# A change to a kernel

A Trainium2 kernel in raw Bass. Each change is traced through the code before it is run; then its result is given, and at the end why.

## The inputs

From the reference program:

~~~python
kernel_name = 'mk_flamingo_gated_d2_seqx_r8_2ea24b'
~~~

The reference program's inputs, by name, type and shape:

~~~text
x: float32 [32, 56, 128]
ctx_768: float32 [32, 1500, 96]
g_xattn: float32 [2]
g_ffn: float32 [2]
L0_xattn_ln1_g: float32 [128]
L0_xattn_ln1_b: float32 [128]
L0_xattn_ln2_g: float32 [96]
L0_xattn_ln2_b: float32 [96]
L0_xattn_Wq: float32 [128, 128]
L0_xattn_bq: float32 [128]
L0_xattn_Wk: float32 [96, 128]
L0_xattn_bk: float32 [128]
L0_xattn_Wv: float32 [96, 128]
L0_xattn_bv: float32 [128]
L0_xattn_Wo: float32 [128, 128]
L0_xattn_bo: float32 [128]
L0_ffn_k0: bool [256, 512]
L0_ffn_k1: bool [512, 512]
L0_ffn_k2: bool [512, 128]
L0_ffn_s0: float32 []
L0_ffn_s1: float32 []
L0_ffn_s2: float32 []
L1_xattn_Wq: float32 [128, 1024]
L1_xattn_Wk: float32 [96, 1024]
L1_xattn_Wv: float32 [96, 1024]
L1_xattn_Wo: float32 [1024, 128]
L1_xattn_bo: float32 [128]
L1_ffn_gate_kernel: float32 [128, 16]
L1_ffn_gate_bias: float32 [16]
L1_ffn_w_gate: float32 [16, 128, 64]
L1_ffn_w_up: float32 [16, 128, 64]
L1_ffn_w_down: float32 [16, 64, 128]
L1_ffn_sw_gate: float32 [128, 128]
L1_ffn_sw_up: float32 [128, 128]
L1_ffn_sw_down: float32 [128, 128]
~~~

## The kernel

This version passes the check below. Parts that the changes do not touch are left out, as marked.

~~~python
import concourse.bass as bass
from concourse import mybir
from contextlib import ExitStack
def flamingo_two_layer_kernel(nc, a, out):
    fp32, bf16, fp16, u8 = mybir.dt.float32, mybir.dt.bfloat16, mybir.dt.float16, mybir.dt.uint8
    ALU = mybir.AluOpType
    ACT = mybir.ActivationFunctionType
    AX = mybir.AxisListType
    NB, S, D = a["x"].shape
    NK, C = a["ctx_768"].shape[1:]
    C1 = C + 1
    TOK = NB * S
    G = 4
    GT = TOK // G
    GB = NB // G
    J = 12
    DJ = 8
    KP = NK // J
    H, DH = 16, 64
    HH = H // 2
    HQ = HH * S
    E0 = a["L0_xattn_Wq"].shape[1]
    MT = 112
    NT = GT // MT
    KC = NK // 3
    FF = a["L0_ffn_k1"].shape[0]
    FT = FF // 128
    NE = a["L1_ffn_w_gate"].shape[0]
    ME = a["L1_ffn_w_gate"].shape[2]
    NP = NE // 2
    EPS = 1e-05
    NREC = 7
    NPART = 3
    NGATE = 29
    STORE_AT = 2
    NU = NE // 2 + 1
    FILL_AT = (4, 5, 11, 12)
    FILL_EVAC = (7, 8, 14, 15)
    LEAD = 3
    ROW_AT = 8
    AHEAD = 7
    REDUCE_AT = AHEAD + 1
    ORDER = [NP] + list(range(NP))
    UN = 2 * J
    NATW = C1 + 1
    ctx = ExitStack()
    with ctx:
        def sb(name, shape, dt=fp32):
            return ctx.enter_context(nc.sbuf_tensor(name, shape, dt))
        def sem(name):
            return ctx.enter_context(nc.semaphore(name))
        def wait(eng, s, value):
            if not isinstance(value, int) or value > 0:
                eng.wait_ge(s, value)
        ps = ctx.enter_context(nc.psum_tensor("ps", [128, 8, 512], fp32))
        def bank16(n, dt):
            return ps[:, n, :].bitcast(dt)
        AU = sb("AU", [128, NB, 2, HQ])
        AUhi = AU[:, :, :, :].bitcast(bf16)
        AUlo = AU[:, :, :, :].bitcast(fp16)
        AUflat = AU[:, :, :, :].rearrange("p b h q -> p (b h q)")
        xT = sb("xT", [128, TOK])
        rstd = sb("rstd", [MT, G, NT])
        xn = sb("xn", [128, TOK])
        work = sb("work", [128, 2 * J * C + 4 * (J * NATW // 2) + 4 * (J * 128 // 2) + 4 * HQ + 4 * (HQ // 2)])
        def carver(flat, at):
            pos = [at]
            def carve(words, dt=fp32, rows=128):
                v = flat[0:rows, pos[0]:pos[0] + words]
                pos[0] += words
                return v if dt == fp32 else v.bitcast(dt)
            return carve
# ... lines 73 to 78 left out
        P = [carve(HQ, rows=KP) for _ in range(4)]
# ... lines 80 to 97 left out
        SLOT = 2 * HQ
# ... lines 99 to 111 left out
        U0 = carve(TOK, rows=C + NPART)
# ... lines 113 to 119 left out
        xh = carve(TOK // 2, bf16)
        xl = carve(TOK // 2, fp16)
# ... lines 122 to 161 left out
        recip = xn[:, TOK - NB * 2 * HQ // 128:TOK]
        mx = sb("mx", [MT, NT, 3])
        mneg = sb("mneg", [MT, NT], bf16)
        mx0 = sb("mx0", [S, 3])
        mneg0 = sb("mneg0", [128, 1], bf16)
        names = """x_in w_in row_in w1_in w2_in const prep_pe prep_ev prep_misc gates
            ln_mean ln_xc ln_sq ln_var ln_ve ln_rs ln_bc ln_xn
            x1 q0 qT a0 a0hi a0lo
            stA smA rsA shA x2 x2s natA_hi natA_lo fillA fevA maxA redA negA mtA rowA qkA expA ploA pvA uA
            sumB invB sumD invD recB bcB unB oB oTB yB ybB xB xh xl h1 r1 hlo1 h2 r2 hlo2 h3 xB2 aq ahi alo zrow
            natC_hi natC_lo fillC fevC maxC redC negC mtC rowC qkC expC ploC pvC uC
            sel recD bcD unD yh ydD xD score lg ge gate cT cTs gt up th zg zu cw moe dn fin tr ev out_done""".split()
        s = {n: sem("s_" + n) for n in names}
        s_rawA = [sem(f"s_rawA{n}") for n in range(4)]
        s_rawC = [sem(f"s_rawC{n}") for n in range(2)]
        ctx_v = a["ctx_768"].rearrange("b (p j) c -> b p (j c)", j=J)
        cvec = lambda n: a[n].rearrange("(p a) -> p a", a=1)
        rvec = lambda n: a[n].rearrange("(a p) -> a p", a=1)
        loads = [
# ... lines 181 to 207 left out
        def cols_of(g):
            return slice(g * GT, g * GT + GT) if isinstance(g, int) else bass.ds(g * GT, GT)
        def later(b, n):
            return not isinstance(b, int) or b + n < NB
        def stage_a_items(eng, body):
            for b in range(4):
                body(b, b)
            with eng.Fori(1, NB // 4 - 1) as i:
                for k in range(4):
                    body(4 * i + k, k)
            for b in range(NB - 4, NB):
                body(b, b % 4)
        def parts_of(width):
            return xn[:, 0:NPART * width].rearrange("p (n k) -> p n k", n=NPART)
        def truncated(v):
            return v.bitcast(bf16)[:, 1::2]
        block = ctx.enter_context(nc.Block())
        @block.sync
        def _(eng):
            for n, (dst, src) in enumerate(loads):
                eng.dma_start(dst, src).then_inc(s["w_in"] if n else s["x_in"], 16)
            for dst, src in loads3:
                eng.dma_start(dst, src).then_inc(s["w2_in"], 16)
            def load_a(b, k):
                wait(eng, s["natA_lo"], b - 3)
                eng.dma_start(raw[k], ctx_v[b]).then_inc(s_rawA[k], 16)
            for b in range(4):
                load_a(b, b)
            with eng.Fori(1, NB // 4) as i:
                for k in range(4):
                    load_a(4 * i + k, k)
            def rows_of(t, n):
                return t[C + n:C + n + 1, :].rearrange("a (p k) -> a p k", p=128)
            eng.wait_ge(s["uA"], NB)
            eng.dma_start(recip[:, 0:TOK // 128], rows_of(U0, 0)).then_inc(s["sumB"], 16)
            eng.wait_ge(s["recB"], NREC)
            for n in range(NPART):
                eng.dma_start(rows_of(U0, n), parts_of(TOK // 128)[:, n, :]).then_inc(s["invB"], 16)
            def load_c(b, k):
                wait(eng, s["natC_lo"], b - 1)
                eng.dma_start(raw[k], ctx_v[b]).then_inc(s_rawC[k], 16)
            eng.wait_ge(s["natA_lo"], NB)
            load_c(0, 0)
            load_c(1, 1)
            with eng.Fori(1, NB // 2) as i:
                for k in range(2):
                    load_c(2 * i + k, k)
            eng.wait_ge(s["uC"], 2 * NB)
            eng.dma_start(recip[:, :], rows_of(AUflat, 0)).then_inc(s["sumD"], 16)
            eng.wait_ge(s["recD"], NREC)
            for n in range(NPART):
                eng.dma_start(rows_of(AUflat, n), parts_of(2 * NB * HQ // 128)[:, n, :]).then_inc(s["invD"], 16)
            out_v = out.rearrange("b s d -> (b s) d").rearrange("(g t p) d -> g p t d", t=NT, p=MT)
            with eng.Fori(0, G) as g:
                eng.wait_ge(s["ev"], g + 1)
                eng.dma_start(out_v[g], ost).then_inc(s["out_done"], 16)
            eng.wait_ge(s["out_done"], 16 * G)
        @block.gpsimd
        def _(eng):
            n = 0
            for t, v in ((ones, 1.0), (mean_w, 1.0 / D), (nhalf, -0.5)):
# ... lines 269 to 281 left out
            eng.memset(mneg0[:, :], 0.0).then_inc(s["const"], 1)
            eng.memset(A0_hi[:, TOK:TOK + 128], 0.0).then_inc(s["const"], 1)
            n += 1 + 1 + 12 + 2
            eng.wait_ge(s["const"], n)
# ... lines 286 to 293 left out
            def layer_norms(k):
                for g in range(G):
                    eng.wait_ge(s["ln_ve"], G * k + g + 1)
                    eng.tensor_tensor(rstd[:, g, :], rstd[:, g, :], nhalf[0:MT, :].to_broadcast([MT, NT]), ALU.pow)\
                       .then_inc(s["ln_rs"], 1)
            layer_norms(0)
            layer_norms(1)
            def rstd_a(b, k):
                eng.wait_ge(s["smA"], 7 * b + 7)
                v = sm[k % 2][:, 4, :]
                eng.tensor_tensor(v, v, nhalf[0:KP, :].to_broadcast([KP, J]), ALU.pow).then_inc(s["rsA"], 1)
            def low_part(b, k, hi, lo):
                src = raw[k].rearrange("p (j c) -> p j c", j=J)
                eng.wait_ge(hi, b + 1)
                eng.tensor_tensor(nat_lo[k][:, :, 0:C], src, nat_hi[k][:, :, 0:C], ALU.subtract)\
                   .then_inc(lo, 1)
            def low_a(b, k):
                low_part(b, k, s["natA_hi"], s["natA_lo"])
            def body_a(b, k):
                if later(b, 2):
                    low_a(b + 2, (k + 2) % 4)
                if later(b, 4):
                    rstd_a(b + 4, k)
            rstd_a(0, 0)
            rstd_a(1, 1)
            low_a(0, 0)
            rstd_a(2, 2)
            low_a(1, 1)
            rstd_a(3, 3)
            stage_a_items(eng, body_a)
            layer_norms(2)
            layer_norms(3)
            eng.wait_ge(s["ln_xn"], 4 * G)
            for g in range(G):
                eng.memset(AU[C:C1, g * GB:g * GB + GB, :, :].rearrange("p b h q -> p (b h q)"), 0.0)\
                   .then_inc(s["zrow"], 1)
            eng.wait_ge(s["zrow"], G)
            low_part(0, 0, s["natC_hi"], s["natC_lo"])
            low_part(1, 1, s["natC_hi"], s["natC_lo"])
            with eng.Fori(1, NB // 2) as i:
                for k in range(2):
                    low_part(2 * i + k, k, s["natC_hi"], s["natC_lo"])
            eng.wait_ge(s["pvC"], UN * NB)
            eng.memset(pairsel, 1.0).then_inc(s["sel"], 1)
            eng.wait_ge(s["sel"], 1)
            eng.affine_select(out=pairsel, in_=pairsel, compare_op=ALU.is_ge, fill=0.0,
                              base=0, pattern=[[-NPART, NE], [0, ME]], channel_multiplier=1)\
               .then_inc(s["sel"], 1)
# ... lines 342 to 348 left out
        def _(eng):
# ... lines 350 to 355 left out
            def layer_norms(k):
                for g in range(G):
                    eng.wait_ge(s["ln_xc"], G * k + g + 1)
                    eng.activation(sqv[:, cols_of(g)], xc[:, cols_of(g)], ACT.Square).then_inc(s["ln_sq"], 1)
# ... lines 360 to 365 left out
            for g in range(G):
                eng.wait_ge(s["a0"], g + 1)
                eng.activation(A0_hi[0:C1, cols_of(g)], ps[0:C1, g, 0:GT], ACT.Copy).then_inc(s["a0hi"], 1)
            def fill_evac(src_bank, q, k, sig):
                T, dt = (T_hi, bf16) if q < 2 else (T_lo, fp16)
                src = bank16(src_bank, dt)[0:C1, 0:6 * 128].rearrange("p (j k) -> p j k", j=6)
                eng.activation(T[k][0:C1, 6 * (q % 2):6 * (q % 2) + 6, 0:KP], src[:, :, 0:KP], ACT.Copy)\
                   .then_inc(sig, 1)
            def high_part(k, sig):
                eng.activation(nat_hi[k][:, :, 0:C], raw[k].rearrange("p (j c) -> p j c", j=J), ACT.Copy)\
                   .then_inc(sig, 1)
            def fill_a(b, k, quarters):
                for q in quarters:
                    eng.wait_ge(s["fillA"], 4 * b + q + 1)
                    fill_evac((4, 7)[q % 2], q, k % 2, s["fevA"])
            def normalise(b, k):
                eng.wait_ge(s["shA"], b + 1)
                v, src = sm[k % 2], raw[k].rearrange("p (j c) -> p j c", j=J)
                for j in range(DJ, J):
                    ins = eng.activation(src[:, j, :], src[:, j, :], ACT.Identity, bias=v[:, 5, j:j + 1],
                                         scale=v[:, 4, j:j + 1])
                ins.then_inc(s["x2s"], 1)
            def high_a(b, k):
                eng.wait_ge(s["x2"], b + 1)
                eng.wait_ge(s["x2s"], b + 1)
                high_part(k, s["natA_hi"])
            def body_a(b, k):
                for u in range(2):
                    eng.wait_ge(s["qkA"], 2 * b + u + 1)
                    wait(eng, s["pvA"], b - 1)
                    slot = 2 * (k % 2) + u
                    eng.activation(P[slot][:, 0:6 * S], ps[0:KP, u, 0:6 * S], ACT.Exp).then_inc(s["expA"], 1)
# ... lines 398 to 402 left out
                eng.wait_ge(s["pvA"], b + 1)
                eng.activation(U0[0:C1, bass.ds(b * S, S)], ps[0:C1, 3, 0:S], ACT.Copy).then_inc(s["uA"], 1)
                if later(b, 2):
                    fill_a(b + 2, (k + 2) % 4, (0, 1))
            normalise(0, 0)
            high_a(0, 0)
            normalise(1, 1)
            high_a(1, 1)
            fill_a(0, 0, (0, 1, 2, 3))
            fill_a(1, 1, (0, 1))
            stage_a_items(eng, body_a)
            for g in range(G):
                eng.wait_ge(s["oB"], g + 1)
                eng.activation(qT[:, cols_of(g)], ps[:, 4 + g, 0:GT], ACT.Identity, bias=bvA[:, :])\
                   .then_inc(s["oTB"], 1)
            for g in range(G):
                eng.wait_ge(s["yB"], g + 1)
                eng.activation(yb[:, cols_of(g)], ps[:, g, 0:GT], ACT.Identity, bias=bo0).then_inc(s["ybB"], 1)
            layer_norms(2)
            for g in range(G):
                eng.wait_ge(s["ln_xn"], 2 * G + g + 1)
                eng.activation(xh[:, cols_of(g)], xn[:, cols_of(g)], ACT.Copy).then_inc(s["xh"], 1)
            def relus(g, bank, tiles, done, sig, scale):
                for m in range(FT):
                    eng.wait_ge(done, FT * g + m + 1)
                    eng.activation(tiles[:, m, :], ps[:, bank + m, 0:GT], ACT.Relu, scale=scale).then_inc(sig, 1)
            relus(0, 0, hf[0], s["h1"], s["r1"], sx[:, 0:1])
            for g in range(G):
                if g >= 2:
                    eng.wait_ge(s["h3"], g - 1)
                relus(g, 4, hf[2 + g % 2], s["h2"], s["r2"], sx[:, 1:2])
                if g + 1 < G:
                    relus(g + 1, 0, hf[(g + 1) % 2], s["h1"], s["r1"], sx[:, 0:1])
            layer_norms(3)
            with eng.Fori(0, G) as g:
                for h in range(H):
                    eng.wait_ge(s["aq"], H * g + h + 1)
                    dst = AUhi[0:C, bass.ds(g * GB, GB), h // HH, (h % HH) * S:(h % HH) * S + S]
                    eng.activation(dst, ps[0:C, h % 8, 0:GT].rearrange("p (b q) -> p b q", b=GB), ACT.Copy)\
                       .then_inc(s["ahi"], 1)
            def u_evac(b, h):
                eng.wait_ge(s["pvC"], UN * b + J * (h + 1))
                eng.activation(AU[0:C1, b, h, :], ps[0:C1, 3 + h, 0:HQ], ACT.Copy).then_inc(s["uC"], 1)
            def high_c(b, k):
                eng.wait_ge(s_rawC[k], 16 * (b // 2) + 16 if isinstance(b, int) else b * 8 + (16 - 8 * k))
                wait(eng, s["pvC"], UN * (b - 1))
                high_part(k, s["natC_hi"])
            def body_c(b, k, first, last):
                for u in range(UN):
                    slot = u % 4
                    eng.wait_ge(s["qkC"], UN * b + u + 1)
                    wait(eng, s["pvC"], UN * b + u - 3)
                    eng.activation(P[slot][:, :], ps[0:KP, u % 3, 0:HQ], ACT.Exp).then_inc(s["expC"], 1)
                    if u == LEAD and not first:
                        u_evac(b - 1, 1)
                        if not last:
                            high_c(b + 1, 1 - k)
                    if u == J + LEAD:
                        u_evac(b, 0)
                    if u in FILL_EVAC and not last:
                        q = FILL_EVAC.index(u)
                        eng.wait_ge(s["fillC"], 4 * (b + 1) + q + 1)
                        fill_evac(7, q, 1 - k, s["fevC"])
            high_c(0, 0)
            high_c(1, 1)
            for q in range(4):
                eng.wait_ge(s["fillC"], q + 1)
                fill_evac(7, q, 0, s["fevC"])
            body_c(0, 0, True, False)
            with eng.Fori(0, NB // 2 - 1) as i:
                body_c(2 * i + 1, 1, False, False)
                body_c(2 * i + 2, 0, False, False)
            body_c(NB - 1, 1, False, True)
            u_evac(NB - 1, 1)
            with eng.Fori(0, G) as g:
                eng.wait_ge(s["yh"], H * g + H)
                eng.activation(ydm, ps[:, 4, 0:GT], ACT.Identity, bias=bo1).then_inc(s["ydD"], 1)
# ... lines 480 to 482 left out
            def store(g):
                eng.wait_ge(s["tr"], g + 1)
                eng.activation(ost, ps[0:MT, 6, :].rearrange("p (t d) -> p t d", t=NT), ACT.Copy)\
                   .then_inc(s["ev"], 1)
            def experts(g, first):
                for i in range(NU):
                    eng.wait_ge(s["gt"], NU * g + max(i, 1) + 1)
                    eng.activation(tnh[i % 2], ps[:, 3 * (i % 2), 0:GT], ACT.Tanh, scale=0.5)\
                       .then_inc(s["th"], 1)
                    if i == 1:
                        eng.wait_ge(s["cT"], g + 1)
                        eng.activation(combT, bank16(6, bf16)[0:NPART * NE, 0:GT], ACT.Copy).then_inc(s["cTs"], 1)
                    if i == STORE_AT + 1 and not first:
                        store(g - 1)
                if not first:
                    eng.wait_ge(s["out_done"], 16 * g)
# ... lines 499 to 503 left out
        def _(eng):
            ev = [0]
            def take():
                eng.wait_ge(s["prep_pe"], ev[0] + 1)
                ev[0] += 1
                return ps[:, ev[0] % 2, :]
# ... lines 510 to 545 left out
            def layer_norms(k, src, src_ready=None):
                for g in range(G):
                    eng.wait_ge(s["ln_mean"], G * k + g + 1)
                    eng.tensor_tensor(xc[:, cols_of(g)], src[:, cols_of(g)], ps[:, g, 0:GT], ALU.subtract)\
                       .then_inc(s["ln_xc"], 1)
                for g in range(G):
                    eng.wait_ge(s["ln_var"], G * k + g + 1)
                    eng.tensor_scalar(rstd[:, g, :], ps[0:MT, 4 + g, 0:NT], EPS, None, ALU.add)\
                       .then_inc(s["ln_ve"], 1)
                for g in range(G):
                    eng.wait_ge(s["ln_bc"], G * k + g + 1)
                    eng.tensor_tensor(xn[:, cols_of(g)], xc[:, cols_of(g)], ps[:, g, 0:GT], ALU.mult)\
                       .then_inc(s["ln_xn"], 1)
# ... lines 559 to 590 left out
            def normalise(b, k):
                eng.wait_ge(s["rsA"], b + 1)
                v, src = sm[k % 2], raw[k].rearrange("p (j c) -> p j c", j=J)
                eng.scalar_tensor_tensor(v[:, 5, :], v[:, 0, :], -1.0, v[:, 4, :], ALU.mult, ALU.mult)\
                   .then_inc(s["shA"], 1)
                for j in range(DJ):
                    ins = eng.tensor_scalar(src[:, j, :], src[:, j, :], v[:, 0, j:j + 1], v[:, 4, j:j + 1],
                                            ALU.subtract, ALU.mult)
                ins.then_inc(s["x2"], 1)
            def maxima_a(b):
                for c in range(3):
                    eng.wait_ge(s["maxA"], 3 * b + c + 1)
                    eng.tensor_reduce(mx0[:, c:c + 1], ps[0:S, 5 + c % 2, 0:KC], AX.X, ALU.max)\
                       .then_inc(s["redA"], 1)
                eng.wait_ge(s["redA"], 3 * b + 3)
                wait(eng, s["mtA"], b)
                eng.tensor_reduce(mneg0[0:S, :], mx0[:, :], AX.X, ALU.max, negate=True).then_inc(s["negA"], 1)
            def row_a(b):
                eng.wait_ge(s["mtA"], b + 1)
                row = A0_hi[C:C1, bass.ds(b * S, S)]
                eng.tensor_tensor(row, bank16(2, bf16)[0:1, 0:S], row, ALU.add).then_inc(s["rowA"], 1)
            def body_a(b, k):
# ... lines 613 to 615 left out
                for u in range(2):
                    slot = 2 * (k % 2) + u
                    eng.wait_ge(s["expA"], 2 * b + u + 1)
                    eng.tensor_tensor(P_lo[slot][:, 0:6 * S], P[slot][:, 0:6 * S],
                                      P[slot].bitcast(bf16)[:, 1:12 * S:2], ALU.subtract).then_inc(s["ploA"], 1)
                if later(b, 4):
                    stats(b + 4, k, range(J // 2, 3 * J // 4))
# ... lines 623 to 631 left out
            stats(1, 1, range(J))
            normalise(0, 0)
            stats(2, 2, range(J))
            normalise(1, 1)
            stats(3, 3, range(J))
            maxima_a(0)
            row_a(0)
            normalise(2, 2)
            stage_a_items(eng, body_a)
            def invert(width, ready, sig):
                r, parts = recip[:, 0:width], parts_of(width)
                eng.memset(parts, 0.0).then_inc(sig, 1)
                eng.wait_ge(ready, 16)
                eng.reciprocal(r, r).then_inc(sig, 1)
                for n in range(NPART):
                    eng.wait_ge(sig, 2 + 2 * n)
                    eng.tensor_copy(truncated(parts[:, n, :]), r).then_inc(sig, 1)
                    if n + 1 < NPART:
                        eng.wait_ge(sig, 3 + 2 * n)
                        eng.tensor_tensor(r, r, parts[:, n, :], ALU.subtract).then_inc(sig, 1)
            invert(TOK // 128, s["sumB"], s["recB"])
            for g in range(G):
                eng.wait_ge(s["bcB"], g + 1)
                eng.tensor_tensor(xc[0:C, cols_of(g)], U0[0:C, cols_of(g)], ps[0:C, g, 0:GT], ALU.mult)\
                   .then_inc(s["unB"], 1)
            for g in range(G):
                eng.wait_ge(s["ybB"], g + 1)
                eng.scalar_tensor_tensor(xT[:, cols_of(g)], yb[:, cols_of(g)], sc[:, 0:1], xT[:, cols_of(g)],
                                         ALU.mult, ALU.add).then_inc(s["xB"], 1)
            eng.wait_ge(s["xB"], G)
            layer_norms(2, xT)
            for g in range(G):
                eng.wait_ge(s["xh"], g + 1)
                eng.tensor_tensor(xl[:, cols_of(g)], xn[:, cols_of(g)], xh[:, cols_of(g)], ALU.subtract)\
                   .then_inc(s["xl"], 1)
            def low_parts(g, at, ready, sig):
                for m in range(FT):
                    eng.wait_ge(ready, FT * g + m + 1)
                    eng.tensor_tensor(hlo[at][:, m, :], hf[at][:, m, :], hf[at][:, m, :].bitcast(bf16)[:, 1:2 * GT:2],
                                      ALU.subtract).then_inc(sig, 1)
            low_parts(0, 0, s["r1"], s["hlo1"])
            for g in range(G):
                low_parts(g, 2 + g % 2, s["r2"], s["hlo2"])
                if g + 1 < G:
                    low_parts(g + 1, (g + 1) % 2, s["r1"], s["hlo1"])
                eng.wait_ge(s["h3"], g + 1)
                eng.scalar_tensor_tensor(xT[:, cols_of(g)], ps[:, 0, 0:GT], sx[:, 2:3], xT[:, cols_of(g)],
                                         ALU.mult, ALU.add).then_inc(s["xB2"], 1)
            eng.wait_ge(s["xB2"], G)
            layer_norms(3, xT)
            with eng.Fori(0, G) as g:
                for h in range(H):
                    eng.wait_ge(s["ahi"], H * g + h + 1)
                    at = (h % HH) * S
                    bs = bass.ds(g * GB, GB)
                    eng.tensor_tensor(AUlo[0:C, bs, h // HH, HQ + at:HQ + at + S],
                                      ps[0:C, h % 8, 0:GT].rearrange("p (b q) -> p b q", b=GB),
                                      AUhi[0:C, bs, h // HH, at:at + S], ALU.subtract).then_inc(s["alo"], 1)
            def maximum(b, n):
                t, c = n // 3 % NT, n % 3
                if n % J == 0:
                    wait(eng, s["negC"], 2 * b + n // J)
                eng.wait_ge(s["maxC"], UN * b + n + 1)
                eng.tensor_reduce(mx[:, t, c:c + 1], ps[0:MT, 5 + n % 2, 0:KC], AX.X, ALU.max)\
                   .then_inc(s["redC"], 1)
                if n % J == J - 1:
                    g = 2 * b + n // J
                    eng.wait_ge(s["redC"], UN * b + n + 1)
                    wait(eng, s["mtC"], g)
                    eng.tensor_reduce(mneg[:, :], mx[:, :, :], AX.X, ALU.max, negate=True).then_inc(s["negC"], 1)
            def row_c(b, h):
                eng.wait_ge(s["mtC"], 2 * b + h + 1)
                eng.tensor_copy(AUhi[C:C1, b, h, 0:HQ], bank16(7, bf16)[0:1, 0:HQ]).then_inc(s["rowC"], 1)
            def body_c(b, k, last):
                for u in range(UN):
                    slot = u % 4
                    eng.wait_ge(s["expC"], UN * b + u + 1)
                    eng.tensor_tensor(P_lo[slot][:, :], P[slot][:, :], P[slot].bitcast(bf16)[:, 1:2 * HQ:2],
                                      ALU.subtract).then_inc(s["ploC"], 1)
                    if u == ROW_AT:
                        row_c(b, 1)
                    if u == ROW_AT + J and not last:
                        row_c(b + 1, 0)
                    if u < REDUCE_AT:
                        maximum(b, UN - REDUCE_AT + u)
                    elif not last:
                        maximum(b + 1, u - REDUCE_AT)
            eng.wait_ge(s["zrow"], G)
            for n in range(UN - REDUCE_AT):
                maximum(0, n)
                if n == J - 1:
                    row_c(0, 0)
            body_c(0, 0, False)
# ... lines 725 to 728 left out
            def residual(g):
                eng.wait_ge(s["ydD"], g + 1)
                eng.scalar_tensor_tensor(xT[:, cols_of(g)], ydm, sc[:, 1:2], xT[:, cols_of(g)], ALU.mult, ALU.add)\
                   .then_inc(s["xD"], 1)
            def head_values(g, first):
                bs = bass.ds(g * GB, GB)
                for h in range(H):
                    at = (h % HH) * S
                    n = H * g + h
                    eng.wait_ge(s["bcD"], n + 1)
                    if h >= 4 or not first:
                        eng.wait_ge(s["yh"], n - 3)
                    eng.tensor_tensor(un[h % 4][0:C, :].rearrange("p (b q) -> p b q", b=GB),
                                      AU[0:C, bs, h // HH, at:at + S],
                                      ps[0:C, h % 4, 0:GT].rearrange("p (b q) -> p b q", b=GB), ALU.mult)\
                       .then_inc(s["unD"], 1)
                    if h == 2 and not first:
                        residual(g - 1)
            invert(2 * NB * HQ // 128, s["sumD"], s["recD"])
            head_values(0, True)
            with eng.Fori(1, G) as g:
                head_values(g, False)
            residual(G - 1)
            eng.wait_ge(s["xD"], G)
            layer_norms(4, xT)
            eng.wait_ge(s["ge"], 1)
            eng.tensor_scalar(gw["e1"], gw["e1"], 1.0, None, ALU.add).then_inc(s["score"], 1)
            eng.wait_ge(s["score"], 1)
            eng.reciprocal(gw["sc"], gw["e1"]).then_inc(s["score"], 1)
            eng.wait_ge(s["score"], 2)
            eng.tensor_tensor(gw["sfc"].rearrange("p (t e) -> p t e", e=NE),
# ... lines 760 to 763 left out
            def routing(g, step):
# ... lines 765 to 768 left out
                n = [(0, 5, 7, 12, 14, 16, 18, 20, 24)[step]]
                def done(ins):
                    n[0] += 1
                    ins.then_inc(s["gate"], 1)
                    eng.wait_ge(s["gate"], n0 + n[0])
                def pairs(v, k, m):
                    v = v.rearrange("p (k m) -> p k m", k=k)
                    sh = [MT, k, m, m]
                    gt, eq = (gw[x][:, 0:k * m * m].rearrange("p (k e j) -> p k e j", k=k, e=m) for x in ("gt", "eq"))
                    return v.unsqueeze(2).to_broadcast(sh), v.unsqueeze(3).to_broadcast(sh), gt, eq
                def compare(v, k, m):
                    other, own, gt, eq = pairs(v, k, m)
                    done(eng.tensor_tensor(gt, other, own, ALU.is_gt))
                    done(eng.tensor_tensor(eq, other, own, ALU.is_equal))
                def combine(v, k, m):
                    _, _, gt, eq = pairs(v, k, m)
                    low = lower[:, 0:m, 0:m].unsqueeze(1).to_broadcast([MT, k, m, m])
                    done(eng.tensor_tensor(eq, eq, low, ALU.mult))
                    done(eng.tensor_tensor(gt, gt, eq, ALU.add))
                def count(v, rank, k, m):
                    done(eng.tensor_reduce(rank.rearrange("p (k m) -> p k m", k=k), pairs(v, k, m)[2], AX.X, ALU.add))
# ... lines 790 to 857 left out
        def _(eng):
# ... lines 859 to 861 left out
            def give():
                n[0] += 1
                wait(eng, s["prep_ev"], n[0] - 2)
                return ps[:, n[0] % 2, :]
# ... lines 866 to 899 left out
            def layer_norms(k, src, ready, count):
                for g in range(G):
                    wait(eng, ready, count + g)
                    eng.matmul(ps[:, g, 0:GT], mean_w[:, :], src[:, cols_of(g)], start=True, stop=True)\
                       .then_inc(s["ln_mean"], 1)
                for g in range(G):
                    eng.wait_ge(s["ln_sq"], G * k + g + 1)
                    for t in range(NT):
                        at = GT * g + MT * t
                        mm = eng.matmul(ps[0:MT, 4 + g, t:t + 1], sqv[:, at:at + MT], mean_w[:, 0:1],
                                        start=True, stop=True)
                    mm.then_inc(s["ln_var"], 1)
                for g in range(G):
                    eng.wait_ge(s["ln_rs"], G * k + g + 1)
                    for t in range(NT):
                        mm = eng.matmul(ps[:, g, MT * t:MT * t + MT], rstd[:, g, t:t + 1].to_broadcast([MT, 128]),
                                        idf[0:MT, 0:MT], start=True, stop=True)
                    mm.then_inc(s["ln_bc"], 1)
# ... lines 918 to 927 left out
            def fill(dst_bank, q, k, sig):
                src, ident, dt = (nat_hi[k], idb, bf16) if q < 2 else (nat_lo[k], idh, fp16)
                dst = bank16(dst_bank, dt)
                for i in range(6):
                    mm = eng.transpose(dst[0:C1, 128 * i:128 * i + KP], src[:, 6 * (q % 2) + i, 0:C1],
                                       ident[0:KP, 0:KP])
                mm.then_inc(sig, 1)
            def scores(dst, T, j, hi, lo, sig):
                eng.matmul(dst, T_hi[T][0:C1, j, :], hi, start=True, stop=False)
                eng.matmul(dst, T_lo[T][0:C1, j, :], hi, start=False, stop=False)
                mm = eng.matmul(dst, T_hi[T][0:C1, j, :], lo, start=False, stop=True)
                if sig is not None:
                    mm.then_inc(sig, 1)
            def values(dst, k, j, slot, c0, width, sig):
                hi = P[slot].bitcast(bf16)[:, 2 * c0 + 1:2 * (c0 + width):2]
                eng.matmul(dst, nat_hi[k][:, j, 0:C1], hi, start=(j == 0), stop=False)
                eng.matmul(dst, nat_lo[k][:, j, 0:C1], hi, start=False, stop=False)
                mm = eng.matmul(dst, nat_hi[k][:, j, 0:C1], P_lo[slot][:, c0:c0 + width], start=False,
                                stop=(j == J - 1))
                if sig is not None:
                    mm.then_inc(sig, 1)
            def fill_a(b, k, quarters):
                for q in quarters:
                    eng.wait_ge(s["natA_hi" if q < 2 else "natA_lo"], b + 1)
                    wait(eng, s["fevA"], 4 * b + q - 1)
                    fill((4, 7)[q % 2], q, k, s["fillA"])
            def maximum_a(b, k, c):
                eng.wait_ge(s["fevA"], 4 * b + (1 if c == 0 else 2))
                wait(eng, s["redA"], 3 * b + max(c - 1, 0))
                eng.matmul(ps[:, 5 + c % 2, 0:KC], A0_hi[0:C1, bass.ds(b * S, 128)],
                           T_hi[k % 2][0:C1, 4 * c:4 * c + 4, 0:KP], start=True, stop=True).then_inc(s["maxA"], 1)
            def shift_a(b):
                eng.wait_ge(s["negA"], b + 1)
                wait(eng, s["rowA"], b)
                eng.transpose(bank16(2, bf16)[0:1, 0:128], mneg0[:, :], idb[:, :]).then_inc(s["mtA"], 1)
            def scores_a(b, k, u):
                wait(eng, s["expA"], 2 * b + u - 1)
                for i in range(6):
                    cs = bass.ds(b * S, S)
                    scores(ps[:, u, S * i:S * i + S], k % 2, 6 * u + i, A0_hi[0:C1, cs], A0_lo[0:C1, cs],
                           s["qkA"] if i == 5 else None)
            def values_a(b, k, u):
                if u == 0:
                    wait(eng, s["uA"], b)
                eng.wait_ge(s["ploA"], 2 * b + u + 1)
                for i in range(6):
                    values(ps[0:C1, 3, 0:S], k, 6 * u + i, 2 * (k % 2) + u, S * i, S,
                           s["pvA"] if 6 * u + i == J - 1 else None)
# ... lines 976 to 992 left out
                    fill_a(b + 2, (k + 2) % 4, (0, 1))
            eng.wait_ge(s["a0lo"], G)
            fill_a(0, 0, (0, 1))
            for c in range(3):
                maximum_a(0, 0, c)
            shift_a(0)
            fill_a(0, 0, (2, 3))
            fill_a(1, 1, (0, 1))
            stage_a_items(eng, body_a)
            eng.wait_ge(s["invB"], 16 * NPART)
            for g in range(G):
                eng.matmul(ps[0:C, g, 0:GT], spread[:, :], truncated(U0[:, cols_of(g)]), start=True, stop=True)\
                   .then_inc(s["bcB"], 1)
            for g in range(G):
                eng.wait_ge(s["unB"], g + 1)
                eng.matmul(ps[:, 4 + g, 0:GT], wvA[:, :], xc[0:C, cols_of(g)], start=True, stop=True)\
                   .then_inc(s["oB"], 1)
            for g in range(G):
                eng.wait_ge(s["oTB"], g + 1)
                eng.matmul(ps[:, g, 0:GT], wo0[:, :], qT[:, cols_of(g)], start=True, stop=True).then_inc(s["yB"], 1)
            layer_norms(2, xT, s["xB"], 1)
            def first(g):
                eng.wait_ge(s["xl"], G if g == 0 else g + 1)
                if g >= 2:
                    eng.wait_ge(s["xB2"], g - 1)
                for m in range(FT):
                    w = w0[:, 128 * m:128 * m + 128]
                    eng.matmul(ps[:, m, 0:GT], w, xh[:, cols_of(g)], start=True, stop=False)
                    eng.matmul(ps[:, m, 0:GT], w, xl[:, cols_of(g)], start=False, stop=True).then_inc(s["h1"], 1)
            def second(g):
                x, lo = hf[g % 2], hlo[g % 2]
                for m in range(FT):
                    for k in range(FT):
                        if m == 0:
                            eng.wait_ge(s["hlo1"], FT * g + k + 1)
                        w = w1[:, k, 128 * m:128 * m + 128]
                        eng.matmul(ps[:, 4 + m, 0:GT], w, x[:, k, :].bitcast(bf16)[:, 1:2 * GT:2],
                                   start=(k == 0), stop=False)
                        mm = eng.matmul(ps[:, 4 + m, 0:GT], w, lo[:, k, :], start=False, stop=(k == FT - 1))
                    mm.then_inc(s["h2"], 1)
            def third(g):
                x, lo = hf[2 + g % 2], hlo[2 + g % 2]
                if g + 1 < G:
                    eng.wait_ge(s["r1"], FT * (g + 1) + 1)
                else:
                    eng.wait_ge(s["xB2"], G - 1)
                for k in range(FT):
                    eng.wait_ge(s["hlo2"], FT * g + k + 1)
                    eng.matmul(ps[:, 0, 0:GT], w2[:, k, :], x[:, k, :].bitcast(bf16)[:, 1:2 * GT:2],
                               start=(k == 0), stop=False)
                    mm = eng.matmul(ps[:, 0, 0:GT], w2[:, k, :], lo[:, k, :], start=False, stop=(k == FT - 1))
                mm.then_inc(s["h3"], 1)
            first(0)
            for g in range(G):
# ... lines 1047 to 1049 left out
                third(g)
            eng.wait_ge(s["xB2"], G)
            layer_norms(3, xT, s["xB2"], 1)
            eng.wait_ge(s["ln_xn"], 4 * G)
            def layer1_queries(g):
                for h in range(H):
                    if h >= 8 or not isinstance(g, int):
                        eng.wait_ge(s["alo"], H * g + h - 7)
                    eng.matmul(ps[0:C, h % 8, 0:GT], Mh[:, h, :], xn[:, cols_of(g)], start=True, stop=True)\
                       .then_inc(s["aq"], 1)
            layer1_queries(0)
            with eng.Fori(1, G) as g:
                layer1_queries(g)
            def fill_c(b, q, k):
                if q % 2 == 0:
                    eng.wait_ge(s["natC_hi" if q == 0 else "natC_lo"], b + 1)
                wait(eng, s["fevC"], 4 * b + q)
                fill(7, q, k, s["fillC"])
            def maximum(b, k, n):
                h, t, c = n // J, n // 3 % NT, n % 3
                if n == 0:
                    eng.wait_ge(s["fevC"], 4 * b + 2)
                wait(eng, s["redC"], UN * b + n - 1)
                eng.matmul(ps[0:MT, 5 + n % 2, 0:KC], AUhi[0:C, b, h, MT * t:MT * t + MT],
                           T_hi[k][0:C, 4 * c:4 * c + 4, 0:KP], start=True, stop=True).then_inc(s["maxC"], 1)
            def shift_c(b, h, filled):
                g = 2 * b + h
                eng.wait_ge(s["negC"], g + 1)
                eng.wait_ge(s["fevC"], filled)
                for t in range(NT):
                    mm = eng.transpose(bank16(7, bf16)[0:1, MT * t:MT * t + MT], mneg[:, t:t + 1],
                                       idb[0:MT, 0:MT])
                mm.then_inc(s["mtC"], 1)
            def qk(b, k, u):
                h, j = u // J, u % J
                if j == 0:
                    eng.wait_ge(s["rowC"], 2 * b + h + 1)
                    eng.wait_ge(s["fevC"], 4 * b + 4)
                wait(eng, s["expC"], UN * b + u - 2)
                scores(ps[:, u % 3, 0:HQ], k, j, AUhi[0:C1, b, h, 0:HQ], AUlo[0:C1, b, h, HQ:2 * HQ], s["qkC"])
            def body_c(b, k, last):
                for u in range(UN):
                    h, j = u // J, u % J
                    if u + LEAD < UN:
                        qk(b, k, u + LEAD)
                    elif not last:
                        qk(b + 1, 1 - k, u + LEAD - UN)
                    if u < AHEAD:
                        maximum(b, k, UN - AHEAD + u)
                    elif not last:
                        maximum(b + 1, 1 - k, u - AHEAD)
                    if j == 0:
                        wait(eng, s["uC"], 2 * b + h - 1)
                    eng.wait_ge(s["ploC"], UN * b + u + 1)
                    values(ps[0:C1, 3 + h, 0:HQ], k, j, u % 4, 0, HQ, s["pvC"])
                    if u in FILL_AT and not last:
                        fill_c(b + 1, FILL_AT.index(u), 1 - k)
                    if u == ROW_AT - 1:
                        shift_c(b, 1, 4 * b + (4 if last else 6))
                    if u == ROW_AT + J - 1 and not last:
                        shift_c(b + 1, 0, 4 * b + 8)
            eng.wait_ge(s["alo"], H * G)
            for q in range(4):
                fill_c(0, q, 0)
            for n in range(UN - AHEAD):
                maximum(0, 0, n)
                if n == J - 1:
                    shift_c(0, 0, 4)
            for u in range(LEAD):
                qk(0, 0, u)
            body_c(0, 0, False)
            with eng.Fori(0, NB // 2 - 1) as i:
                body_c(2 * i + 1, 1, False)
                body_c(2 * i + 2, 0, False)
            body_c(NB - 1, 1, True)
            eng.wait_ge(s["invD"], 16 * NPART)
            eng.wait_ge(s["sel"], 3)
            def spread_row(g, h):
                n = H * g + h
                if h >= 4 or not isinstance(g, int) or g > 0:
                    eng.wait_ge(s["unD"], n - 3)
                at = (h % HH) * S
                part = AUhi[0:C + NPART, bass.ds(g * GB, GB), h // HH, 2 * at + 1:2 * (at + S):2]
                eng.matmul(ps[0:C, h % 4, 0:GT], spread[:, :], part, start=True, stop=True).then_inc(s["bcD"], 1)
            def heads(g, first, last):
                for h in range(H):
                    if h + 2 < H:
                        spread_row(g, h + 2)
                    elif not last:
                        spread_row(g + 1, h + 2 - H)
                    if h == 0 and not first:
                        eng.wait_ge(s["ydD"], g)
                    eng.wait_ge(s["unD"], H * g + h + 1)
                    eng.matmul(ps[:, 4, 0:GT], Nh[:, h, :], un[h % 4][0:C, :], start=(h == 0), stop=(h == H - 1))\
                       .then_inc(s["yh"], 1)
            spread_row(0, 0)
            spread_row(0, 1)
            heads(0, True, False)
            with eng.Fori(1, G - 1) as g:
                heads(g, False, False)
            heads(G - 1, False, True)
            layer_norms(4, xT, s["xD"], 1)
            eng.wait_ge(s["ln_xn"], 5 * G)
            eng.wait_ge(s["w2_in"], 16 * len(loads3))
            for g in range(G):
                for t in range(NT):
                    at = GT * g + MT * t
                    mm = eng.matmul(ps[0:MT, 6, NE * (NT * g + t):NE * (NT * g + t) + NE], xn[:, at:at + MT], gk[:, :],
# ... lines 1158 to 1174 left out
            def weights(i):
                eng.matmul(ps[:, 3 * (i % 2) + 2, 0:GT], pairsel[:, 128 * ORDER[i]:128 * ORDER[i] + 128], combT,
                           start=True, stop=True).then_inc(s["cw"], 1)
            def turn_result(g):
                eng.wait_ge(s["fin"], g + 1)
                for t in range(NT):
                    mm = eng.transpose(ps[0:MT, 6, 128 * t:128 * t + 128], fo[:, MT * t:MT * t + MT], idf[:, :])
                mm.then_inc(s["tr"], 1)
            def experts(g, first, last):
                eng.wait_ge(s["gate"], NGATE * (g + 1))
                if first:
# ... lines 1186 to 1218 left out
_INS = ['x', 'ctx_768', 'g_xattn', 'g_ffn', 'L0_xattn_ln1_g', 'L0_xattn_ln1_b', 'L0_xattn_ln2_g',
# ... lines 1220 to 1224 left out
_SHAPE = (32, 56, 128)
def kernel(**inputs):
# ... lines 1227 to 1232 left out
    for name in _INS:
# ... lines 1234 to 1237 left out
        args[name] = nc.dram_tensor(f"in_{name}_dram", v.shape, _mybir.dt.from_np(v.dtype),
                                    kind="ExternalInput").ap()
    out = nc.dram_tensor("out_0_dram", _SHAPE, _mybir.dt.float32, kind="ExternalOutput").ap()
# ... lines 1241 to 1244 left out
~~~

## The check

Each version is built for the chip and then run in the instruction-level simulator with its race detector on. The run must end, and the outputs must be finite and agree with the reference within bounds. A version can fail by a data race, a semaphore race, a deadlock, NaN or inf, wrong values, a read of memory that it has not written, or a refusal by the build. The simulator fills memory that was never written with NaN and refuses most reads of bytes that still belong to an earlier tile.

## Change 1, to the kernel above

~~~diff
--- before.py
+++ after.py
@@ -168,7 +168,7 @@
             ln_mean ln_xc ln_sq ln_var ln_ve ln_rs ln_bc ln_xn
             x1 q0 qT a0 a0hi a0lo
             stA smA rsA shA x2 x2s natA_hi natA_lo fillA fevA maxA redA negA mtA rowA qkA expA ploA pvA uA
-            sumB invB sumD invD recB bcB unB oB oTB yB ybB xB xh xl h1 r1 hlo1 h2 r2 hlo2 h3 xB2 aq ahi alo zrow
+            sumB invB sumD invD sumE invE recE recB bcB unB oB oTB yB ybB xB xh xl h1 r1 hlo1 h2 r2 hlo2 h3 xB2 aq ahi alo zrow
             natC_hi natC_lo fillC fevC maxC redC negC mtC rowC qkC expC ploC pvC uC
             sel recD bcD unD yh ydD xD score lg ge gate cT cTs gt up th zg zu cw moe dn fin tr ev out_done""".split()
         s = {n: sem("s_" + n) for n in names}
@@ -217,8 +217,9 @@
                     body(4 * i + k, k)
             for b in range(NB - 4, NB):
                 body(b, b % 4)
-        def parts_of(width):
-            return xn[:, 0:NPART * width].rearrange("p (n k) -> p n k", n=NPART)
+        SPAN_B, SPAN_D, SPAN_E = (0, TOK // 128), (0, 3 * GB * SLOT // 128), (3 * GB * SLOT // 128, NB * SLOT // 128)
+        def parts_of(span):
+            return xn[:, NPART * span[0]:NPART * span[1]].rearrange("p (n k) -> p n k", n=NPART)
         def truncated(v):
             return v.bitcast(bf16)[:, 1::2]
         block = ctx.enter_context(nc.Block())
@@ -236,27 +237,32 @@
             with eng.Fori(1, NB // 4) as i:
                 for k in range(4):
                     load_a(4 * i + k, k)
-            def rows_of(t, n):
-                return t[C + n:C + n + 1, :].rearrange("a (p k) -> a p k", p=128)
+            def rows_of(t, span, n):
+                return t[C + n:C + n + 1, 128 * span[0]:128 * span[1]].rearrange("a (p k) -> a p k", p=128)
+            def sums_out(t, span, sig):
+                eng.dma_start(recip[:, span[0]:span[1]], rows_of(t, span, 0)).then_inc(sig, 16)
+            def parts_back(t, span, inverted, sig):
+                eng.wait_ge(inverted, NREC)
+                for n in range(NPART):
+                    eng.dma_start(rows_of(t, span, n), parts_of(span)[:, n, :]).then_inc(sig, 16)
             eng.wait_ge(s["uA"], NB)
-            eng.dma_start(recip[:, 0:TOK // 128], rows_of(U0, 0)).then_inc(s["sumB"], 16)
-            eng.wait_ge(s["recB"], NREC)
-            for n in range(NPART):
-                eng.dma_start(rows_of(U0, n), parts_of(TOK // 128)[:, n, :]).then_inc(s["invB"], 16)
+            sums_out(U0, SPAN_B, s["sumB"])
             def load_c(b, k):
                 wait(eng, s["natC_lo"], b - 1)
                 eng.dma_start(raw[k], ctx_v[b]).then_inc(s_rawC[k], 16)
             eng.wait_ge(s["natA_lo"], NB)
             load_c(0, 0)
             load_c(1, 1)
+            parts_back(U0, SPAN_B, s["recB"], s["invB"])
             with eng.Fori(1, NB // 2) as i:
                 for k in range(2):
                     load_c(2 * i + k, k)
+            eng.wait_ge(s["uC"], 2 * 3 * GB)
+            sums_out(AUflat, SPAN_D, s["sumD"])
+            parts_back(AUflat, SPAN_D, s["recD"], s["invD"])
             eng.wait_ge(s["uC"], 2 * NB)
-            eng.dma_start(recip[:, :], rows_of(AUflat, 0)).then_inc(s["sumD"], 16)
-            eng.wait_ge(s["recD"], NREC)
-            for n in range(NPART):
-                eng.dma_start(rows_of(AUflat, n), parts_of(2 * NB * HQ // 128)[:, n, :]).then_inc(s["invD"], 16)
+            sums_out(AUflat, SPAN_E, s["sumE"])
+            parts_back(AUflat, SPAN_E, s["recE"], s["invE"])
             out_v = out.rearrange("b s d -> (b s) d").rearrange("(g t p) d -> g p t d", t=NT, p=MT)
             with eng.Fori(0, G) as g:
                 eng.wait_ge(s["ev"], g + 1)
@@ -321,6 +327,8 @@
             low_a(1, 1)
             rstd_a(3, 3)
             stage_a_items(eng, body_a)
+            low_part(0, 0, s["natC_hi"], s["natC_lo"])
+            low_part(1, 1, s["natC_hi"], s["natC_lo"])
             layer_norms(2)
             layer_norms(3)
             eng.wait_ge(s["ln_xn"], 4 * G)
@@ -328,8 +336,6 @@
                 eng.memset(AU[C:C1, g * GB:g * GB + GB, :, :].rearrange("p b h q -> p (b h q)"), 0.0)\
                    .then_inc(s["zrow"], 1)
             eng.wait_ge(s["zrow"], G)
-            low_part(0, 0, s["natC_hi"], s["natC_lo"])
-            low_part(1, 1, s["natC_hi"], s["natC_lo"])
             with eng.Fori(1, NB // 2) as i:
                 for k in range(2):
                     low_part(2 * i + k, k, s["natC_hi"], s["natC_lo"])
@@ -411,6 +417,15 @@
             fill_a(0, 0, (0, 1, 2, 3))
             fill_a(1, 1, (0, 1))
             stage_a_items(eng, body_a)
+            def high_c(b, k):
+                eng.wait_ge(s_rawC[k], 16 * (b // 2) + 16 if isinstance(b, int) else b * 8 + (16 - 8 * k))
+                wait(eng, s["pvC"], UN * (b - 1))
+                high_part(k, s["natC_hi"])
+            high_c(0, 0)
+            high_c(1, 1)
+            for q in range(4):
+                eng.wait_ge(s["fillC"], q + 1)
+                fill_evac(7, q, 0, s["fevC"])
             for g in range(G):
                 eng.wait_ge(s["oB"], g + 1)
                 eng.activation(qT[:, cols_of(g)], ps[:, 4 + g, 0:GT], ACT.Identity, bias=bvA[:, :])\
@@ -443,10 +458,6 @@
             def u_evac(b, h):
                 eng.wait_ge(s["pvC"], UN * b + J * (h + 1))
                 eng.activation(AU[0:C1, b, h, :], ps[0:C1, 3 + h, 0:HQ], ACT.Copy).then_inc(s["uC"], 1)
-            def high_c(b, k):
-                eng.wait_ge(s_rawC[k], 16 * (b // 2) + 16 if isinstance(b, int) else b * 8 + (16 - 8 * k))
-                wait(eng, s["pvC"], UN * (b - 1))
-                high_part(k, s["natC_hi"])
             def body_c(b, k, first, last):
                 for u in range(UN):
                     slot = u % 4
@@ -463,11 +474,6 @@
                         q = FILL_EVAC.index(u)
                         eng.wait_ge(s["fillC"], 4 * (b + 1) + q + 1)
                         fill_evac(7, q, 1 - k, s["fevC"])
-            high_c(0, 0)
-            high_c(1, 1)
-            for q in range(4):
-                eng.wait_ge(s["fillC"], q + 1)
-                fill_evac(7, q, 0, s["fevC"])
             body_c(0, 0, True, False)
             with eng.Fori(0, NB // 2 - 1) as i:
                 body_c(2 * i + 1, 1, False, False)
@@ -638,18 +644,22 @@
             row_a(0)
             normalise(2, 2)
             stage_a_items(eng, body_a)
-            def invert(width, ready, sig):
-                r, parts = recip[:, 0:width], parts_of(width)
-                eng.memset(parts, 0.0).then_inc(sig, 1)
-                eng.wait_ge(ready, 16)
-                eng.reciprocal(r, r).then_inc(sig, 1)
-                for n in range(NPART):
-                    eng.wait_ge(sig, 2 + 2 * n)
-                    eng.tensor_copy(truncated(parts[:, n, :]), r).then_inc(sig, 1)
-                    if n + 1 < NPART:
-                        eng.wait_ge(sig, 3 + 2 * n)
-                        eng.tensor_tensor(r, r, parts[:, n, :], ALU.subtract).then_inc(sig, 1)
-            invert(TOK // 128, s["sumB"], s["recB"])
+            def invert(span, ready, sig, steps=range(NREC)):
+                v, parts = recip[:, span[0]:span[1]], parts_of(span)
+                for n in steps:
+                    if n == 0:
+                        ins = eng.memset(parts, 0.0)
+                    elif n == 1:
+                        eng.wait_ge(ready, 16)
+                        ins = eng.reciprocal(v, v)
+                    else:
+                        eng.wait_ge(sig, n)
+                        if n % 2 == 0:
+                            ins = eng.tensor_copy(truncated(parts[:, n // 2 - 1, :]), v)
+                        else:
+                            ins = eng.tensor_tensor(v, v, parts[:, n // 2 - 1, :], ALU.subtract)
+                    ins.then_inc(sig, 1)
+            invert(SPAN_B, s["sumB"], s["recB"])
             for g in range(G):
                 eng.wait_ge(s["bcB"], g + 1)
                 eng.tensor_tensor(xc[0:C, cols_of(g)], U0[0:C, cols_of(g)], ps[0:C, g, 0:GT], ALU.mult)\
@@ -712,6 +722,8 @@
                         row_c(b, 1)
                     if u == ROW_AT + J and not last:
                         row_c(b + 1, 0)
+                    if last and u - REDUCE_AT in range(NREC):
+                        invert(SPAN_D, s["sumD"], s["recD"], (u - REDUCE_AT,))
                     if u < REDUCE_AT:
                         maximum(b, UN - REDUCE_AT + u)
                     elif not last:
@@ -744,7 +756,8 @@
                        .then_inc(s["unD"], 1)
                     if h == 2 and not first:
                         residual(g - 1)
-            invert(2 * NB * HQ // 128, s["sumD"], s["recD"])
+                    if h == 4 and first:
+                        invert(SPAN_E, s["sumE"], s["recE"])
             head_values(0, True)
             with eng.Fori(1, G) as g:
                 head_values(g, False)
@@ -999,6 +1012,14 @@
             fill_a(0, 0, (2, 3))
             fill_a(1, 1, (0, 1))
             stage_a_items(eng, body_a)
+            def fill_c(b, q, k):
+                if q % 2 == 0:
+                    eng.wait_ge(s["natC_hi" if q == 0 else "natC_lo"], b + 1)
+                wait(eng, s["fevC"], 4 * b + q)
+                fill(7, q, k, s["fillC"])
+            for q in range(4):
+                fill_c(0, q, 0)
+            eng.wait_ge(s["fevC"], 4)
             eng.wait_ge(s["invB"], 16 * NPART)
             for g in range(G):
                 eng.matmul(ps[0:C, g, 0:GT], spread[:, :], truncated(U0[:, cols_of(g)]), start=True, stop=True)\
@@ -1060,11 +1081,6 @@
             layer1_queries(0)
             with eng.Fori(1, G) as g:
                 layer1_queries(g)
-            def fill_c(b, q, k):
-                if q % 2 == 0:
-                    eng.wait_ge(s["natC_hi" if q == 0 else "natC_lo"], b + 1)
-                wait(eng, s["fevC"], 4 * b + q)
-                fill(7, q, k, s["fillC"])
             def maximum(b, k, n):
                 h, t, c = n // J, n // 3 % NT, n % 3
                 if n == 0:
@@ -1109,8 +1125,6 @@
                     if u == ROW_AT + J - 1 and not last:
                         shift_c(b + 1, 0, 4 * b + 8)
             eng.wait_ge(s["alo"], H * G)
-            for q in range(4):
-                fill_c(0, q, 0)
             for n in range(UN - AHEAD):
                 maximum(0, 0, n)
                 if n == J - 1:
@@ -1144,7 +1158,9 @@
                        .then_inc(s["yh"], 1)
             spread_row(0, 0)
             spread_row(0, 1)
+            eng.wait_ge(s["uC"], 2 * NB)
             heads(0, True, False)
+            eng.wait_ge(s["invE"], 16 * NPART)
             with eng.Fori(1, G - 1) as g:
                 heads(g, False, False)
             heads(G - 1, False, True)
~~~

### Trace

1. Hunks in order.
 - Names: adds `sumE invE recE`.
 - `parts_of`: takes a span instead of a width, a view of `xn`.
 - Sync: `sums_out`/`parts_back`. `load_c(0,0)` and `load_c(1,1)` now precede the `recB` wait. The AU inversion is split at `uC` 48 and 64.
 - GpSimd: the first two stage C `low_part` calls move before `layer_norms(2)`.
 - Scalar: `high_c(0,0)`, `high_c(1,1)` and four `fill_evac` calls move to just after stage A (bank 7, `T[0]`, `fevC`).
 - Vector: `invert` takes steps. SPAN_D runs inside the last `body_c`, SPAN_E inside `head_values(0, True)`.
 - PE: `fill_c(0,q,0)` moves to just after stage A with a `fevC` 4 wait. `uC` 64 and `invE` waits surround `heads(0, ...)`.

2. Shapes. NB=32, S=56, TOK=1792, G=4, GB=8, HQ=448, SLOT=896. SPAN_B=(0,14); SPAN_D=(0, 24·896/128=168); SPAN_E=(168,224). `recip` is `xn[:,1568:1792]`, 224 wide. Parts: B 0:42, D 0:504, E 504:672, clear of `recip` at 1568. `rows_of(AUflat, SPAN_D, n)` covers columns 0:21504, which is 24·896, exactly batches 0..23 (groups 0..2). SPAN_E covers 21504:28672, batches 24..31 (group 3). Widths agree: 168 and 56 per partition on both sides. Three more semaphores are few against the 256 on the core, of which some are reserved.

3. Early stage C loads. `load_c(0,0)` follows `eng.wait_ge(s["natA_lo"], NB)`, so every stage A read of `raw` by the low parts is over. Each low part waited on `natA_hi`, so the high parts are over too. `load_c(2,0)` waits `natC_lo` ≥ 1, and that low part followed the high part of batch 0. `high_c(2,·)` in the loop waits 2·8+16=32 on `s_rawC[0]`; batch 3 waits 24+8=32 on `s_rawC[1]`. The counts match two loads each.

4. Does the moved `high_c` overwrite `nat_hi[0]` or `nat_hi[1]` while stage A values still read them? For b=0 and b=1 its `pvC` wait is -24 and 0, so it is skipped. Scalar's `body_a` waited `eng.wait_ge(s["pvA"], b + 1)` up to 32, so every values matmul is done. The GpSimd reads are done by `natA_lo` 32, reached through `s_rawC`. `nat_lo[k]` is written after `natC_hi`, hence after the same point. Closed by the `pvA` and `natA_lo` waits.

5. Does `fill_c(0,0,0)` meet a reader of bank 7? Stage A uses banks 4 and 7 for `fill_a`, evacuated under `fevA`; the last quarter is counted 128. `values_a` needs `ploA`, which needs the Exp, which needs scores that read `T_lo`. The `fevA` wait ahead of the scores is among the omitted `body_a` lines. On the printed Scalar order, however, `natC_hi` is signalled after all of Scalar's `fill_a` evacuations, and `fill_c` q=0 waits `natC_hi` ≥ 1. So bank 7 is free whatever those lines say. `T[0]` is rewritten only after `fillC`, which PE signals behind all its stage A matmuls; per the Trainium skill's TensorE page those complete in program order.

6. Cycle check on the early fill. PE waits `natC_hi` and `natC_lo` 1. GpSimd's low part waits `natC_hi`. Scalar waits `s_rawC`. Sync waits `natA_lo` 32 and then loads. None needs `recB` or `invB`. Scalar then waits `fillC` 1..4 while PE waits `fevC` q for q=1,2,3; they alternate and end at 4. Vector's `invert(SPAN_B, ...)` needs `sumB`, issued before the loads. `parts_back` follows and PE meets `invB` 48. No loop.

7. After the fill, PE writes banks 0..3 (`bcB`) and 4..7 (`oB`). Bank 7 is released by `eng.wait_ge(s["fevC"], 4)`. The later `maximum(0,0,0)` wants `fevC` ≥ 2, `qk` wants 4, and `shift_c(0,0,4)` wants 4; all hold. `nat_hi/nat_lo[0..1]` and `T[0]` must now survive layer 0's feed-forward. `work` is sized as two raws (`2 * J * C`), four nat halves, four T, four P and four P_lo. This fits stage C having its own space, while `zrow` waiting on `ln_xn` 4·G points to the layer 0 buffers lying in `AU`. The lines that carve `hf`, `hlo` and the rest are left out, so this is read from the sizes only.

8. SPAN_D on Sync. `uC` counts two per batch in order; 48 means `u_evac(23,1)` is done. All PE reads of AU for batches 0..23 precede it, since `qk` feeds the values it evacuates, and `maximum` runs at most one batch ahead, on higher columns. So `parts_back` writes partitions C..C+2 in columns nobody else touches, and Scalar's evacuations of batches 24..31 go to higher columns. `xn`: its last reader is `layer1_queries`, earlier on PE than any `pvC`, and `uC` follows `pvC`. Overwriting it is ordered.

9. SPAN_D on Vector. In the last batch, u=8 does the memset, u=9 waits `sumD` 16 and takes the reciprocal, and u=10..14 do steps 2..6, each after `eng.wait_ge(sig, n)`. Seven increments make NREC=7. Could u=9 stall for ever? Sync reaches `sumD` after `load_c(31)`, which needs `natC_lo` 30, and after `uC` 48. Both come from batches before 31 and need nothing of Vector's u=9. The reciprocal does not depend on the memset, and step 2 waits for both. Operands are SBUF fp32 or bf16 views, as in the removed function.

10. Heads. PE passes `invD` 48 and `sel` 3, then `spread_row(0,0)` and `(0,1)` write banks 0 and 1. Their last readers are Exps of the last batch, done because values waited `ploC` for every u. Banks 3 and 4 are still being read by `u_evac(31,0)` and `u_evac(31,1)`. The first later writers are `spread_row(0,3)` into bank 3 and the `yh` matmul into bank 4, both inside `heads`, behind `eng.wait_ge(s["uC"], 2 * NB)`.

11. Does Vector read AU before Scalar wrote it? Groups 0..2 are covered by `sumD`, which followed `uC` 48. Group 3 comes after `invert(SPAN_E, ...)`, whose `sumE` follows `uC` 64. Writing `un` early at h=0 waits `bcD` 1, behind every stage C matmul on PE, so even a share with P or nat buffers is free.

12. SPAN_E. The call sits after h=4 of `head_values(0, True)`, with `unD` at 5. `sumE` needs `uC` 64 and `recD` 7 only, so PE idling in `heads(0)` does not close a cycle. `spread_row(1,0)` and `(1,1)` at the end of `heads(0)` read group 1, which is covered by `invD`. Group 3 is first read by `spread_row(3,0)` in `heads(2)`, after `eng.wait_ge(s["invE"], 16 * NPART)`. Rows C+1 and C+2 are filled by n=1 and 2 of `parts_back` before those reads. The later `layer_norms(4)` rewrite of `xn` is behind `xD`, hence behind `invE`.

13. Weighing: no fault was met. The riskiest new access is bank 7 and `T[0]` filled before layer 0's tail, closed by `fevC` 4 before `oB` and by Scalar's order behind `pvA`. The remaining doubt is the unseen carving of layer 0 buffers. The forecast is that the version passes.

Verdict before the run: it passes the check (chance of passing: 84 in 100).

### Result

The version passed the check.

## Why change 1 passed

A near version failed with a data race:

~~~text
PsumBankConflict: PSUM bank conflict (core 0): PE WRITE(ps) and the earlier Activation READ(ps) both use PSUM bank 4, partitions 0-31, and nothing orders them: the earlier instruction is Activation instruction #1522 and engine PE is only synchronized with Activation instructions through #1521.
Prior Instruction I-1637 : ACT Activation wait:S[s_pvC]>=768 out=[dt.float32@AU_set+28224:[[28672, 97], [1, 448]]] in=[dt.float32@ps_set+2048:[[4096, 97], [1, 448]], 0, 1, 0] func=ActivationFunctionType.Copy  update:S[s_uC]++1
[cut]
~~~

From that version to this one:

~~~diff
--- before.py
+++ after.py
@@ -1159,4 +1159,5 @@
             spread_row(0, 0)
             spread_row(0, 1)
+            eng.wait_ge(s["uC"], 2 * NB)
             heads(0, True, False)
             eng.wait_ge(s["invE"], 16 * NPART)
~~~

The risk is early entry into `heads(0, True, False)`, which writes `ps[:, 4, 0:GT]`. The old kernel held PE at `invD`, whose parts Sync sent only after `eng.wait_ge(s["uC"], 2 * NB)`, that is 64. After the change `invD` follows `uC` 48 (2·3·8), and `invE` is awaited only after `heads(0, ...)`. So `invD` no longer covers the last evacuation.

The near version shows the gap. Its Activation waits `s_pvC` ≥ 768 = 24·32, writes AU at 28224 = 31·896 + 448 and reads PSUM word 2048 = 4·512. That is `u_evac(NB - 1, 1)`, reading bank 4. The PE write is likely the first `yh` matmul; the message does not name its line. PE was synchronised one Activation short (#1521 of #1522), likely the last Exp, reached through `ploC`.

The added `eng.wait_ge(s["uC"], 2 * NB)` on PE makes 64 the gate, and the last `uC` increment belongs to that evacuation. The deciding rule is in the message and on the Trainium skill's PSUM page: two engines on one bank and quadrant must be ordered. The page says the hardware does not arbitrate; this conflict on a chip is not run.

The trace in hindsight. Step 10 decided it: it put the `yh` matmul into bank 4 behind `eng.wait_ge(s["uC"], 2 * NB)`. Its words "Banks 3 and 4 are still being read" are false for bank 3. `u_evac(31,0)` runs at u = 12 + 3 = 15, before the last Exp, and PE's last values matmul waited `ploC` 768 behind that Exp; only bank 4 was open, which agrees with #1521 and #1522. The other counts recompute correctly. Step 7 rested on the left-out carving, as it said. The pass shows that the simulator met no overlap there; it does not show the layout.

To carry over. When a wait is lowered so that work can start on part of the data, list every other buffer and PSUM bank the old wait released, and check that each next writer on the waiting engine still has a wait covering the last reader.
